# Attention, 4-bit gated FFN, top-k channel attention and FP8-quantized linear layer

A Trainium2 kernel in Tile, and a series of changes to it. Each change is traced through the code, then its result is given.

The kernel keeps 8 batches of 256 columns in `X` and a layer-normalised copy in `XN`, both [128, 8, 2048] F32 tiles that stay in SBUF. It first runs attention per batch, then an FFN over 22 chunks of inner columns taken in 11 pairs, whose weights ScalarE and VectorE dequantize from integer codes shortly before the matmuls read them. Steps of a top-k selection are placed between that work, and its U8 result is parked in the DRAM tile `maskd`. After `front.close()` a channel stage turns masked statistics into gates through a convolution and a batch norm, and a last stage multiplies e4m3-rounded activations by e4m3-rounded weights held in `wq`. Data dependencies and reuse of pool slots are ordered by semaphores that are generated from the recorded accesses to each tile.

## The inputs

The reference program's inputs, by name, type and shape:

~~~text
x: float32 [8, 256, 1024]
ctx_4096: float32 [8, 256, 1024]
L0_ffn_gate_codes: int32 [2752, 1024]
L0_ffn_gate_scales: float32 [2752, 16]
L0_ffn_up_codes: int32 [2752, 1024]
L0_ffn_up_scales: float32 [2752, 16]
L0_ffn_down_codes: int32 [1024, 2752]
L0_ffn_down_scales: float32 [1024, 43]
L1_xattn_conv_w: float32 [1, 2, 7]
L1_xattn_bn_gamma: float32 [1]
L1_xattn_bn_beta: float32 [1]
L1_ffn_weight: float32 [1024, 1024]
L1_ffn_bias: float32 [1024]
L1_ffn_input_scale: float32 [1]
L1_ffn_weight_scale: float32 [1]
~~~

## The kernel

This version passes the check below.

~~~python
from contextlib import ExitStack
import concourse.bass as bass
import concourse.tile as tile
from concourse import mybir
from concourse.masks import make_identity
from concourse._compat import with_exitstack
F32 = mybir.dt.float32
BF16 = mybir.dt.bfloat16
I32 = mybir.dt.int32
U8 = mybir.dt.uint8
AF = mybir.ActivationFunctionType
ALU = mybir.AluOpType
AX = mybir.AxisListType
PSUM = bass.MemoryType.PSUM
DRAM = bass.MemoryType.DRAM
P = 128
NB = 8
NC = 256
NH = 1024
NK = NH // P
NT = NB * NC
TB = 512
NTB = NT // TB
NI = 2752
EPS = 1e-5
KTOP = 154
NREST = NC - KTOP
LOWEST = -3.4028234663852886e38
POS = [
    (0.08134990185499191, -0.5712189078330994),
    (0.0918029323220253, -0.6719170212745667),
    (0.12190717458724976, -1.0221762657165527),
    (0.2770432233810425, -3.1556482315063477),
]
NEG = [
    (-0.09372339397668839, 0.6533904075622559),
    (-0.11047609895467758, 0.7263457775115967),
    (-0.17111974954605103, 0.8673125505447388),
    (-0.5, 1.0),
]
@with_exitstack
def kernel_body(
    ctx: ExitStack,
    tc: tile.TileContext,
    xT: bass.AP,
    ctxT: bass.AP,
    ctxN: bass.AP,
    gcT: bass.AP,
    gsT: bass.AP,
    ucT: bass.AP,
    usT: bass.AP,
    dcT: bass.AP,
    dsT: bass.AP,
    conv_w: bass.AP,
    bn_gamma: bass.AP,
    bn_beta: bass.AP,
    w8: bass.AP,
    bias8: bass.AP,
    in_scale: bass.AP,
    w_scale: bass.AP,
    outT: bass.AP,
):
    nc = tc.nc
    V, S, G, PE = nc.vector, nc.scalar, nc.gpsimd, nc.tensor
    const = ctx.enter_context(tc.tile_pool(name="const", bufs=1))
    big = ctx.enter_context(tc.tile_pool(name="big", bufs=1))
    tmp = ctx.enter_context(tc.tile_pool(name="tmp", bufs=8))
    dram = ctx.enter_context(tc.tile_pool(name="dram", bufs=1, space=DRAM))
    front = ctx.enter_context(ExitStack())
    topk = front.enter_context(tc.tile_pool(name="topk", bufs=2))
    ident = const.tile([P, P], F32, name="ident")
    make_identity(nc, ident)
    mean_w = const.tile([P, P], F32, name="mean_w")
    G.memset(mean_w, 1.0 / NH)
    eps_t = const.tile([P, 1], F32, name="eps_t")
    G.memset(eps_t, EPS)
    offs = const.tile([P, 8], F32, name="offs")
    for i, (_, e) in enumerate(POS + NEG):
        G.memset(offs[:, i : i + 1], e)
    X = big.tile([P, NK, NT], F32, name="X")
    XN = big.tile([P, NK, NT], F32, name="XN")
    maskd = dram.tile([NH, NT], U8, name="maskd")
    xT_v = xT.rearrange("(k p) t -> p k t", p=P)
    outT_v = outT.rearrange("(k p) t -> p k t", p=P)
    for tb in range(NTB):
        ts = slice(tb * TB, (tb + 1) * TB)
        nc.sync.dma_start(out=X[:, :, ts], in_=xT_v[:, :, ts])
    def spread(ps):
        return ps.unsqueeze(1).to_broadcast([P, NK, TB])
    def layernorm(tb, psp, extra=None):
        ts = slice(tb * TB, (tb + 1) * TB)
        xb, nb = X[:, :, ts], XN[:, :, ts]
        mu = psp.tile([P, TB], F32, tag="stat", name=f"mu")
        for k in range(NK):
            PE.matmul(mu, lhsT=mean_w, rhs=xb[:, k, :], start=k == 0, stop=k == NK - 1)
        V.tensor_tensor(nb, xb, spread(mu), ALU.subtract)
        var = psp.tile([P, TB], F32, tag="stat", name=f"var")
        for k in range(NK):
            sq = tmp.tile([P, TB], F32, tag="t", name="sq")
            S.activation(sq, nb[:, k, :], AF.Square)
            PE.matmul(var, lhsT=mean_w, rhs=sq, start=k == 0, stop=k == NK - 1)
        rstd = tmp.tile([P, TB], F32, tag="t", name="rstd")
        S.activation(rstd, var, AF.Sqrt, bias=eps_t)
        V.reciprocal(rstd, rstd)
        if extra is not None:
            V.tensor_scalar(rstd, rstd, extra, None, ALU.mult)
        V.tensor_tensor(nb, nb, spread(rstd), ALU.mult)
    def topk_steps(lc, b):
        rows, cols = slice(lc * P, (lc + 1) * P), slice(b * NC, (b + 1) * NC)
        wk = topk.tile([P, NC], F32, tag="wk", name="wk")
        def begin():
            raw = topk.tile([P, NC], F32, tag="raw", name="raw")
            nc.sync.dma_start(out=raw, in_=ctxT[rows, cols])
            S.mul(wk, raw, -1.0)
        def rounds(lo, hi):
            for r in range(lo, hi):
                m8 = topk.tile([P, 8], F32, tag="m8", name="m8")
                V.max(m8, wk)
                left = NREST - 8 * r
                if left < 8:
                    V.memset(m8[:, left:8], LOWEST)
                V.match_replace(wk, m8, wk, LOWEST)
        def end():
            rounds(9, 13)
            mk = topk.tile([P, NC], U8, tag="mk", name="mk")
            V.tensor_scalar(mk, wk, LOWEST, None, ALU.is_gt)
            nc.sync.dma_start(out=maskd[rows, cols], in_=mk)
        return [lambda: (begin(), rounds(0, 5)), lambda: rounds(5, 9), end]
    todo_topk = [(lc, b) for lc in range(NK) for b in range(NB)]
    with (
        tc.tile_pool(name="att", bufs=2) as att,
        tc.tile_pool(name="att_ps", bufs=2, space=PSUM) as aps,
    ):
        ctxT_v = ctxT.rearrange("(k p) t -> p k t", p=P)
        kts, vns = {}, {}
        def load(b):
            kts[b] = att.tile([P, NK, NC], F32, tag="kt", name="kt")
            nc.sync.dma_start(out=kts[b], in_=ctxT_v[:, :, b * NC : (b + 1) * NC])
            vns[b] = att.tile([P, 2, NH], F32, tag="vn", name="vn")
            nc.sync.dma_start(out=vns[b], in_=ctxN[b].rearrange("(j p) s -> p j s", p=P))
        load(0)
        for tb in range(NTB):
            layernorm(tb, aps)
            for b in (2 * tb, 2 * tb + 1):
                if b + 1 < NB:
                    load(b + 1)
                kt, vn = kts.pop(b), vns.pop(b)
                cols = slice(b * NC, (b + 1) * NC)
                sim = aps.tile([P, 2, NC], F32, tag="sim", name="sim")
                for j in range(2):
                    q0 = b * NC + j * P
                    for k in range(NK):
                        PE.matmul(
                            sim[:, j, :],
                            lhsT=XN[:, k, q0 : q0 + P],
                            rhs=kt[:, k, :],
                            start=k == 0,
                            stop=k == NK - 1,
                        )
                scale = float(NC) ** -0.5
                nmax = att.tile([P, 2], F32, tag="nmax", name="nmax")
                V.tensor_reduce(nmax, sim, AX.X, ALU.max)
                V.tensor_scalar(nmax, nmax, -scale, None, ALU.mult)
                pr = att.tile([P, 2, NC], F32, tag="pr", name="pr")
                den = att.tile([P, 2], F32, tag="den", name="den")
                for j in range(2):
                    S.activation(
                        pr[:, j, :],
                        sim[:, j, :],
                        AF.Exp,
                        bias=nmax[:, j : j + 1],
                        scale=scale,
                        accum_out=den[:, j : j + 1],
                    )
                V.reciprocal(den, den)
                for j in range(2):
                    V.tensor_scalar(pr[:, j, :], pr[:, j, :], den[:, j : j + 1], None, ALU.mult)
                for k2 in range(NK // 2):
                    o = aps.tile([P, 2, NC], F32, tag="o", name="o")
                    for h in range(2):
                        k = 2 * k2 + h
                        for j in range(2):
                            PE.matmul(
                                o[:, h, :],
                                lhsT=vn[:, j, k * P : (k + 1) * P],
                                rhs=pr[:, j, :],
                                start=j == 0,
                                stop=j == 1,
                            )
                    xs = X[:, 2 * k2 : 2 * k2 + 2, cols]
                    V.tensor_tensor(xs, xs, o, ALU.add)
                for step in topk_steps(*todo_topk.pop(0)):
                    step()
    with (
        tc.tile_pool(name="wts", bufs=2) as wts,
        tc.tile_pool(name="raw", bufs=3) as rawp,
        tc.tile_pool(name="inter", bufs=10) as interp,
        tc.tile_pool(name="ffn_ps", bufs=2, space=PSUM) as fps,
    ):
        chunks = [(i, min(P, NI - i)) for i in range(0, NI, P)]
        pairs = [(c, c + 1) for c in range(0, len(chunks), 2)]
        def dequant(w, codes, scales):
            lines = []
            for i, (slope, _) in enumerate(POS + NEG):
                t = tmp.tile([P, TB], F32, tag="t", name="line")
                tv = t[: w.shape[0], : w.free_size()]
                tv = tv.rearrange("p (a b) -> p a b", b=w.shape[-1]) if w.ndim == 3 else tv
                S.activation(
                    tv,
                    codes,
                    AF.Relu if i % 4 == 0 else AF.Identity,
                    bias=offs[: w.shape[0], i : i + 1],
                    scale=slope,
                )
                lines.append(tv)
                if i % 4:
                    V.tensor_tensor(lines[i - i % 4], lines[i - i % 4], tv, ALU.max)
            V.tensor_tensor(lines[0], lines[0], lines[4], ALU.subtract)
            V.tensor_tensor(w, lines[0], scales, ALU.mult)
        def dequant_in(w, c, half, codesT, scalesT):
            i0, cw = chunks[c]
            ks = slice(half * NK // 2, (half + 1) * NK // 2)
            cd = rawp.tile([P, NK // 2, P], I32, tag="cd", name="cd")
            nc.sync.dma_start(
                out=cd[:, :, :cw],
                in_=codesT.rearrange("(k p) i -> p k i", p=P)[:, ks, i0 : i0 + cw],
            )
            sc = rawp.tile([P, NK // 2, P], F32, tag="sc", name="sc")
            sv = scalesT.rearrange("(k g) i -> g k i", g=2)
            for g in range(2):
                nc.gpsimd.dma_start(
                    out=sc[64 * g : 64 * (g + 1), :, :cw],
                    in_=sv[g, ks, i0 : i0 + cw].partition_broadcast(64),
                )
            dequant(w[:, ks, :cw], cd[:, :, :cw], sc[:, :, :cw])
        def dequant_down(w, c, half):
            i0, cw = chunks[c]
            hs = slice(half * TB, (half + 1) * TB)
            cd = rawp.tile([P, TB], I32, tag="cd", name="cd")
            nc.sync.dma_start(out=cd[:cw], in_=dcT[i0 : i0 + cw, hs])
            sc = rawp.tile([P, TB], F32, tag="sc", name="sc")
            for g in range(cw // 64):
                nc.gpsimd.dma_start(
                    out=sc[64 * g : 64 * (g + 1)],
                    in_=dsT[i0 // 64 + g, hs].partition_broadcast(64),
                )
            dequant(w[:cw, hs], cd[:cw], sc[:cw])
        W = {}
        def gate_up_steps(c):
            W["g", c] = wts.tile([P, NK, P], F32, tag="wg", name="wg")
            W["u", c] = wts.tile([P, NK, P], F32, tag="wu", name="wu")
            return [
                lambda kind=kind, half=half: dequant_in(
                    W[kind, c], c, half, *((gcT, gsT) if kind == "g" else (ucT, usT))
                )
                for kind in "gu"
                for half in range(2)
            ]
        def down_steps(c):
            W["d", c] = wts.tile([P, NH], F32, tag="wd", name="wd")
            return [lambda half=half: dequant_down(W["d", c], c, half) for half in range(2)]
        background = []
        def some_topk(n):
            for _ in range(n):
                if not background and todo_topk:
                    background.extend(topk_steps(*todo_topk.pop(0)))
                if background:
                    background.pop(0)()
        for tb in range(NTB):
            layernorm(tb, fps)
            if tb == 0:
                ahead = gate_up_steps(pairs[0][0]) + gate_up_steps(pairs[0][1])
            for step in ahead[2 * tb : 2 * tb + 2]:
                step()
        for s, (ca, cb) in enumerate(pairs):
            more = s + 1 < len(pairs)
            inter = {}
            for n, c in enumerate((ca, cb)):
                cw = chunks[c][1]
                if n == 0:
                    ahead = down_steps(ca) + down_steps(cb)
                else:
                    ahead = gate_up_steps(pairs[s + 1][0]) if more else []
                wg, wu = W.pop(("g", c)), W.pop(("u", c))
                for tb in range(NTB):
                    ts = slice(tb * TB, (tb + 1) * TB)
                    ps = {}
                    for kind, w in (("g", wg), ("u", wu)):
                        ps[kind] = fps.tile([P, TB], F32, tag=kind, name=f"ps_{kind}")
                        for k in range(NK):
                            PE.matmul(
                                ps[kind][:cw],
                                lhsT=w[:, k, :cw],
                                rhs=XN[:, k, ts],
                                start=k == 0,
                                stop=k == NK - 1,
                            )
                    it = interp.tile([P, TB], F32, tag="it", name="it")
                    S.activation(it[:cw], ps["g"][:cw], AF.Silu)
                    V.tensor_tensor(it[:cw], it[:cw], ps["u"][:cw], ALU.mult)
                    inter[n, tb] = it
                    if ahead:
                        ahead.pop(0)()
                    some_topk(1 + (tb % 2))
            ahead = gate_up_steps(pairs[s + 1][1]) if more else []
            wd = [W.pop(("d", c)) for c in (ca, cb)]
            for tb in range(NTB):
                ts = slice(tb * TB, (tb + 1) * TB)
                for k in range(NK):
                    y = fps.tile([P, TB], F32, tag="stat", name="y")
                    for n, c in enumerate((ca, cb)):
                        cw = chunks[c][1]
                        PE.matmul(
                            y,
                            lhsT=wd[n][:cw, k * P : (k + 1) * P],
                            rhs=inter[n, tb][:cw],
                            start=n == 0,
                            stop=n == 1,
                        )
                    V.tensor_tensor(X[:, k, ts], X[:, k, ts], y, ALU.add)
                if ahead:
                    ahead.pop(0)()
                some_topk(1)
        while background or todo_topk:
            some_topk(1)
    front.close()
    last = ctx.enter_context(tc.tile_pool(name="last", bufs=1))
    wq = last.tile([P, NK, NH], BF16, name="wq")
    isc = last.tile([P, 1], F32, name="isc")
    wsc = last.tile([P, 1], F32, name="wsc")
    osc = last.tile([P, 1], F32, name="osc")
    bias_t = last.tile([P, NK], F32, name="bias_t")
    nc.sync.dma_start(out=isc, in_=in_scale.partition_broadcast(P))
    nc.sync.dma_start(out=wsc, in_=w_scale.partition_broadcast(P))
    nc.sync.dma_start(out=bias_t, in_=bias8)
    V.tensor_tensor(osc, isc, wsc, ALU.mult)
    V.reciprocal(isc, isc)
    V.reciprocal(wsc, wsc)
    def to_e4m3(out, y, pool, n):
        a = pool.tile([P, n], F32, tag="c", name="qa")
        q = pool.tile([P, n], F32, tag="c", name="qq")
        if y.ndim == 3:
            av = a.rearrange("p (a b) -> p a b", b=y.shape[-1])
            qv = q.rearrange("p (a b) -> p a b", b=y.shape[-1])
        else:
            av, qv = a, q
        V.tensor_scalar(av.bitcast(I32), y.bitcast(I32), 0x7F800000, None, ALU.bitwise_and)
        V.tensor_scalar(av, av, 2.0**-6, 1.5 * 2.0**20, ALU.max, ALU.mult)
        V.tensor_tensor(qv, y, av, ALU.add)
        V.tensor_tensor(qv, qv, av, ALU.subtract)
        S.activation(av, qv, AF.Identity, scale=1.1 * 2.0**119)
        V.scalar_tensor_tensor(out, av, 0.0, qv, ALU.mult, ALU.add)
    with (
        tc.tile_pool(name="chan", bufs=1) as ch,
        tc.tile_pool(name="chan2", bufs=5) as ch2,
        tc.tile_pool(name="chan_ps", bufs=1, space=PSUM) as cps,
        tc.tile_pool(name="ln_ps", bufs=2, space=PSUM) as lps,
    ):
        maskd_v = maskd.rearrange("(k p) t -> p k t", p=P)
        cw_t = ch.tile([16, 14], F32, name="cw_t")
        nc.sync.dma_start(out=cw_t, in_=conv_w.partition_broadcast(16))
        gam = ch.tile([16, 1], F32, name="gam")
        nc.sync.dma_start(out=gam, in_=bn_gamma.partition_broadcast(16))
        bet = ch.tile([16, 1], F32, name="bet")
        nc.sync.dma_start(out=bet, in_=bn_beta.partition_broadcast(16))
        same = ch.tile([16, 2, 8], F32, name="same")
        G.memset(same, 1.0)
        G.affine_select(
            out=same, in_=same, compare_op=ALU.is_ge, fill=0.0, base=0,
            pattern=[[-8, 2], [0, 8]], channel_multiplier=1,
        )
        G.affine_select(
            out=same, in_=same, compare_op=ALU.is_ge, fill=0.0, base=7,
            pattern=[[8, 2], [0, 8]], channel_multiplier=-1,
        )
        same = same.rearrange("p a b -> p (a b)")
        for tb in range(NTB):
            layernorm(tb, lps)
        st = ch.tile([P, NK, 2, 2, NB], F32, name="st")
        HB = NB // 2
        for k in range(NK):
            mask = ch2.tile([P, NT], U8, tag="mask", name="mask", bufs=2)
            nc.sync.dma_start(out=mask, in_=maskd_v[:, k, :])
            for h in range(2):
                ts, bs = slice(h * NH, (h + 1) * NH), slice(h * HB, (h + 1) * HB)
                cf = ch2.tile([P, NH], F32, tag="c", name="cf")
                sf = ch2.tile([P, NH], F32, tag="c", name="sf")
                V.tensor_tensor(cf, XN[:, k, ts], mask[:, ts], ALU.mult)
                V.tensor_tensor(sf, XN[:, k, ts], cf, ALU.subtract)
                for i, f in enumerate((cf, sf)):
                    fv = f.rearrange("p (b c) -> p b c", c=NC)
                    V.tensor_reduce(st[:, k, 0, i, bs], fv, AX.X, ALU.max)
                    for b in range(HB):
                        junk = ch2.tile([P, NC], F32, tag="junk", name="junk", bufs=2)
                        at_b = slice(h * HB + b, h * HB + b + 1)
                        S.activation(junk, fv[:, b, :], AF.Copy, accum_out=st[:, k, 1, i, at_b])
        for i, n in enumerate((KTOP, NREST)):
            mv = st[:, :, 1, i, :]
            V.tensor_scalar(mv, mv, 1.0 / NC, NC / n, ALU.mult, ALU.mult)
        pad = ch.tile([16, 2, NH + 6], F32, name="pad")
        V.memset(pad, 0.0)
        for m in range(2):
            for h in range(2):
                pt = cps.tile([16, NH // 2], F32, tag="pt", name="pt")
                for k4 in range(NK // 2):
                    k = h * NK // 2 + k4
                    PE.transpose(
                        pt[:, k4 * P : (k4 + 1) * P],
                        st[:, k, m].rearrange("p s b -> p (s b)"),
                        ident,
                    )
                V.tensor_copy(pad[:, m, 3 + h * NH // 2 : 3 + (h + 1) * NH // 2], pt)
        z = ch.tile([16, NH], F32, name="z")
        V.tensor_scalar(z, pad[:, 0, 0:NH], cw_t[:, 0:1], None, ALU.mult)
        for i in range(1, 14):
            m, j = divmod(i, 7)
            V.scalar_tensor_tensor(
                z, pad[:, m, j : j + NH], cw_t[:, i : i + 1], z, ALU.mult, ALU.add
            )
        rs = ch.tile([16, 4], F32, name="rs")
        V.tensor_reduce(rs[:, 0:1], z, AX.X, ALU.add)
        tot = cps.tile([16, 1], F32, tag="tot", name="tot")
        PE.matmul(tot, lhsT=same, rhs=rs[:, 0:1], start=True, stop=True)
        V.tensor_scalar(rs[:, 1:2], tot, 1.0 / (NB * NH), None, ALU.mult)
        V.tensor_scalar(z, z, rs[:, 1:2], None, ALU.subtract)
        zq = ch2.tile([16, NH], F32, tag="c", name="zq")
        S.activation(zq, z, AF.Square, accum_out=rs[:, 2:3])
        tot = cps.tile([16, 1], F32, tag="tot", name="tot")
        PE.matmul(tot, lhsT=same, rhs=rs[:, 2:3], start=True, stop=True)
        S.activation(rs[:, 3:4], tot, AF.Sqrt, bias=eps_t[:16], scale=1.0 / (NB * NH))
        V.reciprocal(rs[:, 3:4], rs[:, 3:4])
        V.tensor_scalar(z, z, rs[:, 3:4], gam, ALU.mult, ALU.mult)
        S.activation(z, z, AF.Relu, bias=bet)
        S.activation(z, z, AF.Sigmoid)
        at = ch.tile([P, NK, 2, NB], F32, name="at")
        pa = cps.tile([P, NK, 16], F32, tag="pa", name="pa")
        for k in range(NK):
            PE.transpose(pa[:, k, :], z[:, k * P : (k + 1) * P], ident[:16, :16])
        V.tensor_copy(at.rearrange("p k s b -> p k (s b)"), pa)
        dif = ch.tile([P, NK, NB], F32, name="dif")
        V.tensor_tensor(dif, at[:, :, 0, :], at[:, :, 1, :], ALU.subtract)
        for k in range(NK):
            ws = ch2.tile([P, NH], F32, tag="c", name="ws")
            nc.sync.dma_start(out=ws, in_=w8[k * P : (k + 1) * P, :])
            V.tensor_scalar(ws, ws, wsc, None, ALU.mult)
            to_e4m3(wq[:, k, :], ws, ch2, NH)
        for tb in range(NTB):
            ts = slice(tb * TB, (tb + 1) * TB)
            mask = ch2.tile([P, NK, TB], U8, tag="mask", name="mask", bufs=2)
            nc.sync.dma_start(out=mask, in_=maskd_v[:, :, ts])
            for k in range(NK):
                wt = tmp.tile([P, TB], F32, tag="t", name="wt")
                for j in range(2):
                    b = 2 * tb + j
                    V.tensor_scalar(
                        wt[:, j * NC : (j + 1) * NC],
                        mask[:, k, j * NC : (j + 1) * NC],
                        dif[:, k, b : b + 1],
                        at[:, k, 1, b : b + 1],
                        ALU.mult,
                        ALU.add,
                    )
                V.tensor_tensor(wt, wt, XN[:, k, ts], ALU.mult)
                V.tensor_tensor(X[:, k, ts], X[:, k, ts], wt, ALU.add)
    with (
        tc.tile_pool(name="f8", bufs=4) as f8,
        tc.tile_pool(name="f8_ps", bufs=2, space=PSUM) as qps,
    ):
        for tb in range(NTB):
            ts = slice(tb * TB, (tb + 1) * TB)
            layernorm(tb, qps, extra=isc)
            xq = f8.tile([P, NK, TB], BF16, tag="xq", name="xq", bufs=2)
            for h in range(4):
                ks = slice(h * NK // 4, (h + 1) * NK // 4)
                to_e4m3(xq[:, ks, :], XN[:, ks, ts], f8, TB * NK // 4)
            for o in range(NK):
                ps = qps.tile([P, TB], F32, tag="acc", name="acc")
                for k in range(NK):
                    PE.matmul(
                        ps,
                        lhsT=wq[:, k, o * P : (o + 1) * P],
                        rhs=xq[:, k, :],
                        start=k == 0,
                        stop=k == NK - 1,
                    )
                ot = f8.tile([P, TB], F32, tag="ot", name="ot")
                S.activation(ot, ps, AF.Identity, bias=bias_t[:, o : o + 1], scale=osc)
                V.tensor_tensor(ot, ot, X[:, o, ts], ALU.add)
                nc.sync.dma_start(out=outT_v[:, o, ts], in_=ot)
def kernel(**inputs):
    import numpy as _np
    import concourse.bacc as _bacc
    import concourse.tile as _tile
    from concourse import mybir as _mybir
    from concourse.bass_utils import run_bass_kernel_spmd as _run
    x = _np.asarray(inputs["x"])[:, ::-1]
    c = _np.asarray(inputs["ctx_4096"])[:, ::-1]
    get = lambda name: _np.asarray(inputs[name])
    laid = {
        "xT": x.transpose(2, 0, 1).reshape(NH, NT),
        "ctxT": c.transpose(2, 0, 1).reshape(NH, NT),
        "ctxN": c,
        "gate_codes": get("L0_ffn_gate_codes").T,
        "gate_scales": get("L0_ffn_gate_scales").T,
        "up_codes": get("L0_ffn_up_codes").T,
        "up_scales": get("L0_ffn_up_scales").T,
        "down_codes": get("L0_ffn_down_codes").T,
        "down_scales": get("L0_ffn_down_scales").T,
        "conv_w": get("L1_xattn_conv_w").reshape(14),
        "bn_gamma": get("L1_xattn_bn_gamma"),
        "bn_beta": get("L1_xattn_bn_beta"),
        "weight": get("L1_ffn_weight"),
        "bias": get("L1_ffn_bias").reshape(NK, P).T,
        "input_scale": get("L1_ffn_input_scale"),
        "weight_scale": get("L1_ffn_weight_scale"),
    }
    nc = _bacc.Bacc("TRN2", target_bir_lowering=False, num_devices=1)
    arrays, args = {}, []
    for name, a in laid.items():
        a = _np.ascontiguousarray(a)
        arrays[f"in_{name}_dram"] = a
        args.append(
            nc.dram_tensor(f"in_{name}_dram", a.shape, _mybir.dt.from_np(a.dtype), kind="ExternalInput").ap()
        )
    args.append(nc.dram_tensor("out_0_dram", (NH, NT), _mybir.dt.float32, kind="ExternalOutput").ap())
    with _tile.TileContext(nc) as tc:
        kernel_body(tc, *args)
    r = _run(nc, [arrays], core_ids=[0])
    got = _np.asarray(r.results[0]["out_0_dram"]).reshape(NH, NB, NC)
    return _np.ascontiguousarray(got.transpose(1, 2, 0)[:, ::-1])
~~~

## The check

Each version is built for the chip and then run in the instruction-level simulator with its race detector on. The run must end, and the outputs must be finite and agree with the reference within bounds. A version can fail by a data race (a PSUM bank conflict among them), a semaphore race, a deadlock, NaN or inf, wrong values, a read of memory that it has not written, or a refusal by the build. The simulator fills memory that was never written with NaN and refuses most reads of bytes that still belong to an earlier tile. Tile gives a tile its slot at its first write; tiles of one tag take their slots in the order in which the code first writes them, while other ready work may be reordered; a deadlock over slots is found when the kernel is built.

## Change 1, to the kernel above

~~~diff
--- before.py
+++ after.py
@@ -356,7 +356,10 @@
         tc.tile_pool(name="chan_ps", bufs=1, space=PSUM) as cps,
         tc.tile_pool(name="ln_ps", bufs=2, space=PSUM) as lps,
     ):
+        mask = ch.tile([P, NK, NT], BF16, name="mask")
         maskd_v = maskd.rearrange("(k p) t -> p k t", p=P)
+        for k in range(NK):
+            nc.sync.dma_start(out=mask[:, k, :], in_=maskd_v[:, k, :])
         cw_t = ch.tile([16, 14], F32, name="cw_t")
         nc.sync.dma_start(out=cw_t, in_=conv_w.partition_broadcast(16))
         gam = ch.tile([16, 1], F32, name="gam")
~~~

The change adds to pool `chan` a BF16 tile `mask` for all of `maskd` and fills it with one `nc.sync` DMA per `k`. Two things are to be checked: whether a DMA issued on `nc.sync` may move U8 `maskd_v` into BF16 `mask`, and whether `chan` with this tile fits in SBUF beside `X`, `XN`, `tmp`, `last` and `chan2`.

`maskd = dram.tile([NH, NT], U8, name="maskd")` holds one-byte integers, and the rearrangement into `maskd_v` changes only the axes. `mask = ch.tile([P, NK, NT], BF16, name="mask")` holds two-byte floats, so `nc.sync.dma_start(out=mask[:, k, :], in_=maskd_v[:, k, :])` asks the transfer to convert every element. `nc.sync` issues through the hardware descriptor generator. The Trainium skill's DMA page ties a cast during DMA to the software generator, which is GpSimd's, and says that this is enforced at build time. The first of the eight calls, k = 0, is therefore refused.

The size is a second fault. `mask` takes 8 × 2048 × 2 B = 32 KiB per partition, and the other tiles of `chan` take 14.03 KiB. `const`, `X`, `XN`, `tmp` and `last` take 161.2 KiB, and `chan2` needs 5 × 4 + 2 × 4 + 2 × 1 = 30 KiB. The sum is 237.2 KiB against about 208 KiB usable. The cast is met first, because its line is traced while `chan2` has no tile yet.

Verdict: the build refuses it.

Result: the version was refused by the build.

~~~text
ValueError: only gpsimd can initiate dmas that cast (dtypes that differ, or float32r to float32r), but attempted to cast in_=AP(tensor=Tile(name='maskd_89', shape=VecI64([1024, 2048]), dtype=dt.uint8, base_partition=0, manual_sbuf_range=None, manual_base_name=None, donated_from=None), offset=0, ap=[[2048, 128], [1, 2048]], const_val=None, runtime_checks=(), dep_tracking_offset=None) to out=AP(tensor=Tile(name='mask_11053', shape=VecI64([128, 8, 2048]), dtype=dt.bfloat16, base_partition=0, manual_sbuf_range=None, manual_base_name=None, donated_from=None), offset=0, ap=[[16384, 128], [1, 2048]], const_val=None, runtime_checks=(), dep_tracking_offset=None)
  line 530, in kernel: kernel_body(tc, *args)
  line 362, in kernel_body: nc.sync.dma_start(out=mask[:, k, :], in_=maskd_v[:, k, :])
~~~

## Change 2, to the kernel above

~~~diff
--- before.py
+++ after.py
@@ -105,6 +105,37 @@
         if extra is not None:
             V.tensor_scalar(rstd, rstd, extra, None, ALU.mult)
         V.tensor_tensor(nb, nb, spread(rstd), ALU.mult)
+    def to_e4m3(out, y, pool, tag, n):
+        a = pool.tile([P, n], F32, tag=tag, name="qa")
+        q = pool.tile([P, n], F32, tag=tag, name="qq")
+        if y.ndim == 3:
+            av = a.rearrange("p (a b) -> p a b", b=y.shape[-1])
+            qv = q.rearrange("p (a b) -> p a b", b=y.shape[-1])
+        else:
+            av, qv = a, q
+        V.tensor_scalar(av.bitcast(I32), y.bitcast(I32), 0x7F800000, None, ALU.bitwise_and)
+        V.tensor_scalar(av, av, 2.0**-6, 1.5 * 2.0**20, ALU.max, ALU.mult)
+        V.tensor_tensor(qv, y, av, ALU.add)
+        V.tensor_tensor(qv, qv, av, ALU.subtract)
+        S.activation(av, qv, AF.Identity, scale=1.1 * 2.0**119)
+        V.scalar_tensor_tensor(out, av, 0.0, qv, ALU.mult, ALU.add)
+    wq_d = dram.tile([NH, NH], BF16, name="wq_d")
+    isc = const.tile([P, 1], F32, name="isc")
+    wsc = const.tile([P, 1], F32, name="wsc")
+    osc = const.tile([P, 1], F32, name="osc")
+    nc.sync.dma_start(out=isc, in_=in_scale.partition_broadcast(P))
+    nc.sync.dma_start(out=wsc, in_=w_scale.partition_broadcast(P))
+    V.tensor_tensor(osc, isc, wsc, ALU.mult)
+    V.reciprocal(isc, isc)
+    V.reciprocal(wsc, wsc)
+    def quantize_weight(k, h):
+        rows, cols = slice(k * P, (k + 1) * P), slice(h * TB, (h + 1) * TB)
+        ws = tmp.tile([P, TB], F32, tag="t", name="ws")
+        nc.sync.dma_start(out=ws, in_=w8[rows, cols])
+        V.tensor_scalar(ws, ws, wsc, None, ALU.mult)
+        wb = topk.tile([P, TB], BF16, tag="raw", name="wb")
+        to_e4m3(wb, ws, tmp, "t", TB)
+        nc.sync.dma_start(out=wq_d[rows, cols], in_=wb)
     def topk_steps(lc, b):
         rows, cols = slice(lc * P, (lc + 1) * P), slice(b * NC, (b + 1) * NC)
         wk = topk.tile([P, NC], F32, tag="wk", name="wk")
@@ -126,6 +157,7 @@
             V.tensor_scalar(mk, wk, LOWEST, None, ALU.is_gt)
             nc.sync.dma_start(out=maskd[rows, cols], in_=mk)
         return [lambda: (begin(), rounds(0, 5)), lambda: rounds(5, 9), end]
+    todo_weight = [(k, h) for k in range(NK) for h in range(NH // TB)]
     todo_topk = [(lc, b) for lc in range(NK) for b in range(NB)]
     with (
         tc.tile_pool(name="att", bufs=2) as att,
@@ -228,7 +260,7 @@
             sc = rawp.tile([P, NK // 2, P], F32, tag="sc", name="sc")
             sv = scalesT.rearrange("(k g) i -> g k i", g=2)
             for g in range(2):
-                nc.gpsimd.dma_start(
+                nc.sync.dma_start(
                     out=sc[64 * g : 64 * (g + 1), :, :cw],
                     in_=sv[g, ks, i0 : i0 + cw].partition_broadcast(64),
                 )
@@ -260,12 +292,14 @@
             W["d", c] = wts.tile([P, NH], F32, tag="wd", name="wd")
             return [lambda half=half: dequant_down(W["d", c], c, half) for half in range(2)]
         background = []
-        def some_topk(n):
+        def some_background(n):
             for _ in range(n):
                 if not background and todo_topk:
                     background.extend(topk_steps(*todo_topk.pop(0)))
                 if background:
                     background.pop(0)()
+                elif todo_weight:
+                    quantize_weight(*todo_weight.pop(0))
         for tb in range(NTB):
             layernorm(tb, fps)
             if tb == 0:
@@ -301,7 +335,7 @@
                     inter[n, tb] = it
                     if ahead:
                         ahead.pop(0)()
-                    some_topk(1 + (tb % 2))
+                    some_background(1 + (tb % 2))
             ahead = gate_up_steps(pairs[s + 1][1]) if more else []
             wd = [W.pop(("d", c)) for c in (ca, cb)]
             for tb in range(NTB):
@@ -320,36 +354,15 @@
                     V.tensor_tensor(X[:, k, ts], X[:, k, ts], y, ALU.add)
                 if ahead:
                     ahead.pop(0)()
-                some_topk(1)
-        while background or todo_topk:
-            some_topk(1)
+                some_background(1)
+        while background or todo_topk or todo_weight:
+            some_background(1)
     front.close()
     last = ctx.enter_context(tc.tile_pool(name="last", bufs=1))
     wq = last.tile([P, NK, NH], BF16, name="wq")
-    isc = last.tile([P, 1], F32, name="isc")
-    wsc = last.tile([P, 1], F32, name="wsc")
-    osc = last.tile([P, 1], F32, name="osc")
     bias_t = last.tile([P, NK], F32, name="bias_t")
-    nc.sync.dma_start(out=isc, in_=in_scale.partition_broadcast(P))
-    nc.sync.dma_start(out=wsc, in_=w_scale.partition_broadcast(P))
     nc.sync.dma_start(out=bias_t, in_=bias8)
-    V.tensor_tensor(osc, isc, wsc, ALU.mult)
-    V.reciprocal(isc, isc)
-    V.reciprocal(wsc, wsc)
-    def to_e4m3(out, y, pool, n):
-        a = pool.tile([P, n], F32, tag="c", name="qa")
-        q = pool.tile([P, n], F32, tag="c", name="qq")
-        if y.ndim == 3:
-            av = a.rearrange("p (a b) -> p a b", b=y.shape[-1])
-            qv = q.rearrange("p (a b) -> p a b", b=y.shape[-1])
-        else:
-            av, qv = a, q
-        V.tensor_scalar(av.bitcast(I32), y.bitcast(I32), 0x7F800000, None, ALU.bitwise_and)
-        V.tensor_scalar(av, av, 2.0**-6, 1.5 * 2.0**20, ALU.max, ALU.mult)
-        V.tensor_tensor(qv, y, av, ALU.add)
-        V.tensor_tensor(qv, qv, av, ALU.subtract)
-        S.activation(av, qv, AF.Identity, scale=1.1 * 2.0**119)
-        V.scalar_tensor_tensor(out, av, 0.0, qv, ALU.mult, ALU.add)
+    nc.sync.dma_start(out=wq, in_=wq_d.rearrange("(k p) o -> p k o", p=P))
     with (
         tc.tile_pool(name="chan", bufs=1) as ch,
         tc.tile_pool(name="chan2", bufs=5) as ch2,
@@ -439,11 +452,6 @@
         V.tensor_copy(at.rearrange("p k s b -> p k (s b)"), pa)
         dif = ch.tile([P, NK, NB], F32, name="dif")
         V.tensor_tensor(dif, at[:, :, 0, :], at[:, :, 1, :], ALU.subtract)
-        for k in range(NK):
-            ws = ch2.tile([P, NH], F32, tag="c", name="ws")
-            nc.sync.dma_start(out=ws, in_=w8[k * P : (k + 1) * P, :])
-            V.tensor_scalar(ws, ws, wsc, None, ALU.mult)
-            to_e4m3(wq[:, k, :], ws, ch2, NH)
         for tb in range(NTB):
             ts = slice(tb * TB, (tb + 1) * TB)
             mask = ch2.tile([P, NK, TB], U8, tag="mask", name="mask", bufs=2)
@@ -472,7 +480,7 @@
             xq = f8.tile([P, NK, TB], BF16, tag="xq", name="xq", bufs=2)
             for h in range(4):
                 ks = slice(h * NK // 4, (h + 1) * NK // 4)
-                to_e4m3(xq[:, ks, :], XN[:, ks, ts], f8, TB * NK // 4)
+                to_e4m3(xq[:, ks, :], XN[:, ks, ts], f8, "c", TB * NK // 4)
             for o in range(NK):
                 ps = qps.tile([P, TB], F32, tag="acc", name="acc")
                 for k in range(NK):
~~~

The change quantizes `w8` in background steps of the FFN phase, passes the result through `wq_d` to `wq`, and loads the gate and up scales on `nc.sync`. Two things are to be checked: whether every block of `wq_d` is written before the load of `wq` reads it, and whether `quantize_weight` can share tags `"t"` and `"raw"` without a circular wait for slots.

`todo_weight` lists 8 × 2 = 16 blocks of [128, 512], which cover `wq_d` exactly. Attention takes 8 of the 64 top-k entries and leaves 56 × 3 = 168 steps. Each of 11 pairs gives 6 + 6 + 4 = 16 background turns, 176 in all, so 8 blocks are quantized there and the `while` loop does the other 8 before `front.close()`. The load of `wq` reads all of `wq_d`, so the tracked dependency makes it wait for all 16 stores to complete.

A `quantize_weight` call holds `ws`, `qa` and `qq`, three of eight `"t"` slots, and its last reads precede the next call. `dequant` uses eight and also finishes inside its call. `wb` needs 512 × 2 B, the 1 KiB of a `"raw"` slot; `S.mul` frees each `raw` and a store frees each `wb`. Every slot wait points backward in the code, so no circle closes.

`kernel` converts no dtype, and the ten floating inputs already loaded on `nc.sync` all match F32 tiles; the gate and up scales are float32 as well, so their loads into F32 `sc` are plain copies too.

Verdict: it passes the check.

Result: the version passed the check.

## Change 3, on top of change 2

~~~diff
--- before.py
+++ after.py
@@ -90,11 +90,11 @@
     def layernorm(tb, psp, extra=None):
         ts = slice(tb * TB, (tb + 1) * TB)
         xb, nb = X[:, :, ts], XN[:, :, ts]
-        mu = psp.tile([P, TB], F32, tag="stat", name=f"mu")
+        mu = psp.tile([P, TB], F32, tag="stat", name="mu")
         for k in range(NK):
             PE.matmul(mu, lhsT=mean_w, rhs=xb[:, k, :], start=k == 0, stop=k == NK - 1)
         V.tensor_tensor(nb, xb, spread(mu), ALU.subtract)
-        var = psp.tile([P, TB], F32, tag="stat", name=f"var")
+        var = psp.tile([P, TB], F32, tag="stat", name="var")
         for k in range(NK):
             sq = tmp.tile([P, TB], F32, tag="t", name="sq")
             S.activation(sq, nb[:, k, :], AF.Square)
@@ -272,7 +272,7 @@
             nc.sync.dma_start(out=cd[:cw], in_=dcT[i0 : i0 + cw, hs])
             sc = rawp.tile([P, TB], F32, tag="sc", name="sc")
             for g in range(cw // 64):
-                nc.gpsimd.dma_start(
+                nc.sync.dma_start(
                     out=sc[64 * g : 64 * (g + 1)],
                     in_=dsT[i0 // 64 + g, hs].partition_broadcast(64),
                 )
@@ -460,13 +460,12 @@
                 wt = tmp.tile([P, TB], F32, tag="t", name="wt")
                 for j in range(2):
                     b = 2 * tb + j
-                    V.tensor_scalar(
+                    S.activation(
                         wt[:, j * NC : (j + 1) * NC],
                         mask[:, k, j * NC : (j + 1) * NC],
-                        dif[:, k, b : b + 1],
-                        at[:, k, 1, b : b + 1],
-                        ALU.mult,
-                        ALU.add,
+                        AF.Identity,
+                        bias=at[:, k, 1, b : b + 1],
+                        scale=dif[:, k, b : b + 1],
                     )
                 V.tensor_tensor(wt, wt, XN[:, k, ts], ALU.mult)
                 V.tensor_tensor(X[:, k, ts], X[:, k, ts], wt, ALU.add)
~~~

The change loads the down scales on `nc.sync`, computes `wt` with `S.activation` instead of `V.tensor_scalar`, and drops two needless f-string prefixes. Two things are to be checked: whether the `AF.Identity` activation of U8 `mask` with pointer operands `dif` and `at` gives the same `wt`, and whether the `nc.sync` loads fill every row of `sc` that `dequant` reads.

`mk` comes from `ALU.is_gt`, so `mask` holds only 0 and 1. `V.tensor_scalar` computed `mask * dif + at`; the Trainium skill's ScalarE page gives an activation as `func(scale * in + bias)`, with the affine part one fp32 fused multiply-add. Multiplying by 0 or 1 is exact, so both forms round only the sum. `dequant` already gives an activation integer input, the I32 `codes`, so U8 input is expected to be converted alike, and `S.activation(ot, ps, AF.Identity, ...)` already takes two [P, 1] pointers. `dif[:, k, b : b + 1]` and `at[:, k, 1, b : b + 1]` keep their indices, so both 256-column halves of `wt` agree.

In `dequant_down`, `cw` is 128 for 21 chunks and 64 for the last. `range(cw // 64)` fills rows 0–127 or 0–63, all 512 columns, and `dequant` reads `sc[:cw]`, exactly those rows. The last chunk has i0 = 2688 and reads scale row 42, the final one of 2752 / 64 = 43. The version it starts from already copies `gsT` and `usT` on `nc.sync` into F32 `sc` tiles, and `dsT`, the third array of such scales, is float32 too, which makes its load a plain copy.

Verdict: it passes the check.

Result: the version passed the check.

## Change 4, to the kernel above

~~~diff
--- before.py
+++ after.py
@@ -463,13 +463,13 @@
                 V.tensor_tensor(wt, wt, XN[:, k, ts], ALU.mult)
                 V.tensor_tensor(X[:, k, ts], X[:, k, ts], wt, ALU.add)
     with (
-        tc.tile_pool(name="f8", bufs=4) as f8,
+        tc.tile_pool(name="f8", bufs=2) as f8,
         tc.tile_pool(name="f8_ps", bufs=2, space=PSUM) as qps,
     ):
         for tb in range(NTB):
             ts = slice(tb * TB, (tb + 1) * TB)
             layernorm(tb, qps, extra=isc)
-            xq = f8.tile([P, NK, TB], BF16, tag="xq", name="xq", bufs=2)
+            xq = f8.tile([P, NK, TB], BF16, tag="xq", name="xq")
             for h in range(4):
                 ks = slice(h * NK // 4, (h + 1) * NK // 4)
                 to_e4m3(xq[:, ks, :], XN[:, ks, ts], f8, TB * NK // 4)
@@ -483,7 +483,7 @@
                         start=k == 0,
                         stop=k == NK - 1,
                     )
-                ot = f8.tile([P, TB], F32, tag="ot", name="ot")
+                ot = f8.tile([P, TB], F32, tag="ot", name="ot", bufs=4)
                 S.activation(ot, ps, AF.Identity, bias=bias_t[:, o : o + 1], scale=osc)
                 V.tensor_tensor(ot, ot, X[:, o, ts], ALU.add)
                 nc.sync.dma_start(out=outT_v[:, o, ts], in_=ot)
~~~

The change lowers pool `f8` to two buffers, lets `xq` use that default, and gives `ot` four buffers of its own. Two things are to be checked: whether two slots of tag `"c"` serve `qa` and `qq` across successive `to_e4m3` calls without a circular wait, and whether each `xq` slot is held until the matmuls that read it finish.

Each `to_e4m3` call in this stage first writes `qa`, then `qq`, and its closing `V.scalar_tensor_tensor(out, av, 0.0, qv, ALU.mult, ALU.add)` is the last reader of both. Two `"c"` slots therefore hold one whole call. The next call's `qa` waits for that closing operation, which needs only `qa`, `qq` and an `xq` slot, all of which precede it in the code. The 16 calls run one after another through two slots, and no wait points at a later call.

`xq` had `bufs=2` and now takes the pool's two, so its count is unchanged. Each `xq` is read by 8 × 8 matmuls, and the block two trips later can take the slot only after the last of them. Those matmuls need `"acc"` banks, which `S.activation` frees into four `ot` slots, which the output DMAs free in turn; none of these needs a later `xq`.

In bytes the pool takes 2 × 4 + 2 × 8 + 4 × 2 = 32 KiB per partition, beside 161.2 KiB for `const`, `X`, `XN`, `tmp` and `last`. That is 193.2 KiB of about 208 KiB usable.

Verdict: it passes the check.

Result: the version passed the check.

## Change 5, on top of change 4

~~~diff
--- before.py
+++ after.py
@@ -463,7 +463,7 @@
                 V.tensor_tensor(wt, wt, XN[:, k, ts], ALU.mult)
                 V.tensor_tensor(X[:, k, ts], X[:, k, ts], wt, ALU.add)
     with (
-        tc.tile_pool(name="f8", bufs=2) as f8,
+        tc.tile_pool(name="f8", bufs=4) as f8,
         tc.tile_pool(name="f8_ps", bufs=2, space=PSUM) as qps,
     ):
         for tb in range(NTB):
~~~

The change raises the default buffer count of pool `f8` from two to four, while `ot` keeps its explicit four. Two things are to be checked: whether tags `"c"`, `"xq"` and `"ot"` at their resulting counts fit in SBUF beside `X`, `XN`, `tmp` and `wq`, and whether `qa` and `qq` rotate through the `"c"` slots only after their readers finish.

In the version it starts from, `xq = f8.tile([P, NK, TB], BF16, tag="xq", name="xq")` carries no count of its own, so it follows the pool default. With `bufs=4`, tag `"c"` has four tiles of [128, 1024] F32, 4 × 4 = 16 KiB per partition. Tag `"xq"` has four of 8 × 512 × 2 B, 4 × 8 = 32 KiB. Tag `"ot"` stays at 4 × 2 = 8 KiB. Pool `f8` thus asks for 56 KiB.

Still open around it are `X` and `XN` at 64 KiB each, `tmp` at 8 × 2 = 16 KiB, `last` with the 16 KiB of `wq` and four 32 B tiles, and `const` at 1.06 KiB: 161.2 KiB. The Trainium skill's SBUF page gives about 208 KiB usable per partition, which leaves under 47 KiB. `f8` cannot be placed.

The rotation itself is in order: `qa` and `qq` end at the closing `V.scalar_tensor_tensor` of their call, and four slots hold two calls. The build stops at the space for `f8` all the same.

Verdict: the build refuses it.

Result: the version was refused by the build.

~~~text
ValueError: Not enough space for pool "f8" with 56 kb per partition, max_allocated=0 in MemoryType.SB. There was 46.65625 kb per partition left
  Pool allocated at kernel.py:466
  line 527, in kernel: kernel_body(tc, *args)
~~~
